# A change to a kernel

A Trainium2 kernel in raw Bass. Each change is traced through the code before it is run; then its result is given, and at the end why.

## The inputs

From the reference program:

~~~python
kernel_name = 'mk_adj_resnorm_d4_adj_256_e5f05c'
~~~

The reference program's inputs, by name, type and shape:

~~~text
x: float32 [128, 64, 256]
adj: float32 [64, 64]
L0_gnn_W1: float32 [256, 128]
L0_gnn_b1: float32 [128]
L0_gnn_W2: float32 [128, 256]
L0_gnn_b2: float32 [256]
L1_gnn_W1: float32 [512, 256]
L1_gnn_b1: float32 [512]
L1_gnn_g1: float32 [512]
L1_gnn_be1: float32 [512]
L1_gnn_W2: float32 [256, 512]
L1_gnn_b2: float32 [256]
L1_gnn_g2: float32 [256]
L1_gnn_be2: float32 [256]
L2_gnn_W_lin: float32 [256, 256]
L2_gnn_W_val: float32 [256, 256]
L2_gnn_a: float32 [4, 64]
L2_gnn_W_out: float32 [256, 256]
L2_gnn_src: int32 [512]
L2_gnn_dst: int32 [512]
L3_gnn_Wg0: float32 [256, 256]
L3_gnn_bg0: float32 [256]
L3_gnn_Wg1: float32 [256, 256]
L3_gnn_bg1: float32 [256]
L3_gnn_Wih: float32 [4, 1024, 256]
L3_gnn_Whh: float32 [4, 1024, 256]
L3_gnn_bih: float32 [4, 1024]
L3_gnn_bhh: float32 [4, 1024]
~~~

## The kernel

This version passes the check below. Parts that the changes do not touch are left out, as marked.

~~~python
from contextlib import ExitStack, contextmanager
import concourse.bass as bass
# ... lines 3 to 8 stand in the diff
AX = mybir.AxisListType.X
P = 128
N = 64
D = 256
# ... lines 13 to 15 left out
TIE = 2.0 ** -30
BIG = 1e30
ROOT2 = 2.0 ** 0.5
class Chain:
    def __init__(self, eng, sem, entries):
        self.eng, self.sem, self.entries, self.n, self.turns = eng, sem, entries, 0, 0
    def go(self, ins):
        ins.then_inc(self.sem, 1)
        self.n += 1
    def link(self, ins):
        self.go(ins)
        self.eng.wait_ge(self.sem, self.turns + self.n)
    @contextmanager
    def loop(self, count, per_turn, start=0):
        at, outer = self.n, self.turns
        self.eng.sem_inc(self.entries, 1)
        with self.eng.Fori(start, start + count) as i:
            self.turns = outer + (i - start) * per_turn
            yield i
            assert self.n - at == per_turn, (self.n - at, per_turn)
        self.n, self.turns = at + count * per_turn, outer
# ... lines 37 to 44 left out
def constant_tables():
# ... lines 46 to 48 left out
    parts = dict(eye=p == c, not_eye=p != c, below=p > c + 1, first=p == c + 1, from_first=p > c, tie=(c - p) * TIE, sub=c == p - 1, sup=c == p + 1)
# ... lines 50 to 53 left out
    return np.concatenate([parts[k].astype(np.float32) for k in TABLES], 1)
class Mem:
    def __init__(self, nc, ctx):
        self.nc, self.ctx = nc, ctx
        self.ps = ctx.enter_context(nc.psum_tensor("ps", [P, 8 * 512], F32))
    def sb(self, name, shape, dt=F32):
        return self.ctx.enter_context(self.nc.sbuf_tensor(name, shape, dt))
    def sem(self, name):
        return self.ctx.enter_context(self.nc.semaphore(name))
def scope(nc, ctx):
    held = []
    def sb(name, shape, dt=F32):
        return ctx.enter_context(nc.sbuf_tensor(name, shape, dt))
    def sem(name):
        held.append(ctx.enter_context(nc.semaphore(name)))
        return held[-1]
    def clear():
        with nc.Block() as block:
            @block.gpsimd
            def _(pool):
                for s in held:
                    pool.sem_clear(s)
    sem.clear = clear
    return sb, sem
def spectral_basis(nc, m, io):
    with ExitStack() as ctx:
        sb, sem = scope(nc, ctx)
        at, width = table_slices()
        tab = sb("tab", [N, width])
        T = {k: tab[:, a:b] for k, (a, b) in at.items()}
# ... lines 84 to 87 left out
        low = sb("low", [N, 2 * N])
        col = sb("col", [N, 64])
# ... lines 90 to 113 left out
        with nc.Block() as block:
            @block.sync
            def _(sp):
                sp.dma_start(tab[:, :], io["tables"]).then_inc(tables_in, 16)
                sp.dma_start(adj2[:, 0, :], io["adj"]).then_inc(adj_in, 16)
                sp.dma_start(adj2[:, 1, :], io["adj_t"]).then_inc(adj_in, 16)
                sp.wait_ge(tables_in, 16)
                sp.wait_ge(adj_in, 32)
                load_weights(m, io, sp)
                sp.wait_ge(bd_zero, 1)
                for h in range(2):
                    sp.dma_start(m.bd_adj[h * N:(h + 1) * N, h * N:(h + 1) * N], io["adj_t"]).then_inc(bd_adj_in, 16)
                sp.wait_ge(bd_adj_in, 32)
            @block.gpsimd
            def _(pool):
                pool.memset(m.bd_adj[:, :], 0.0).then_inc(bd_zero, 1)
                pool.wait_ge(tables_in, 16)
                pool.wait_ge(adj_in, 32)
                load_rows(m, io, pool)
                pool.memset(m.bd_u[:, :], 0.0).then_inc(bd_zero, 1)
                pool.memset(m.bd_ut[:, :], 0.0).then_inc(bd_zero, 1)
                pool.memset(m.bd_hat[:, :], 0.0).then_inc(bd_zero, 1)
            @block.scalar
            def _(act):
                act.wait_ge(sqrt_in, 1)
                act.activation(c(4, 2), c(2, 2), ACT.Sqrt).then_inc(sqrt_out, 1)
                with act.Fori(0, reflectors) as k:
                    act.wait_ge(square_out, k + 1)
                    act.activation(c(7), ps[0:N, 1536:1537], ACT.Sqrt).then_inc(sqrt_out, 1)
                with act.Fori(0, LEVELS) as l:
                    act.wait_ge(sq2_in, l * 2 + 1)
                    act.activation(c(59), c(58), ACT.Sqrt).then_inc(sq2_out, 1)
                    act.wait_ge(sq2_in, l * 2 + 2)
                    act.activation(c(59), c(58), ACT.Sqrt).then_inc(sq2_out, 1)
# ... lines 148 to 419 left out
G = 4
GROUPS = 16
TILES = G * GROUPS
ROWS = TILES * P
GR = G * P
# ... lines 425 to 443 left out
def layer_norm(nc, m, tag, out=None):
    with ExitStack() as ctx:
        sb, sem = scope(nc, ctx)
        var, root, inv, corr, shift = (sb(f"{tag}_{k}", [P, TILES]) for k in ("var", "root", "inv", "corr", "shift"))
        step, turns = sem(f"{tag}_step"), sem(f"{tag}_turns")
        var_in, root_out, scales_out = sem(f"{tag}_var_in"), sem(f"{tag}_root_out"), sem(f"{tag}_scales_out")
        even_done, odd_done, stored = sem(f"{tag}_even_done"), sem(f"{tag}_odd_done"), sem(f"{tag}_stored")
        with nc.Block() as block:
            @block.vector
            def _(dve):
                link = Chain(dve, step, turns).link
                nc.vector.tensor_scalar(var[:, :], m.mv[:, :, 1], EPS, None, ALU.add).then_inc(var_in, 1)
                dve.wait_ge(root_out, 1)
                inverse_root(nc, link, inv[:, :], root[:, :], var[:, :], corr[:, :])
                nc.vector.scalar_tensor_tensor(shift[:, :], m.mv[:, :, 0], -1.0, inv[:, :], ALU.mult, ALU.mult)\
                    .then_inc(scales_out, 1)
                with dve.Fori(0, TILES // 2) as i:
                    x = m.X[:, bass.ds(i * 2, 1), :]
                    nc.vector.tensor_scalar(x, x, m.mv[:, bass.ds(i * 2, 1), 0], inv[:, bass.ds(i * 2, 1)],
                                            ALU.subtract, ALU.mult).then_inc(even_done, 1)
            @block.scalar
            def _(act):
                act.wait_ge(var_in, 1)
                nc.scalar.activation(root[:, :], var[:, :], ACT.Sqrt).then_inc(root_out, 1)
                act.wait_ge(scales_out, 1)
                with act.Fori(0, TILES // 2) as i:
                    x = m.X[:, bass.ds(i * 2 + 1, 1), :]
                    nc.scalar.activation(x, x, ACT.Identity, bias=shift[:, bass.ds(i * 2 + 1, 1)],
                                         scale=inv[:, bass.ds(i * 2 + 1, 1)]).then_inc(odd_done, 1)
            if out is not None:
                @block.sync
                def _(sp):
                    view = out.rearrange("(t p) d -> p t d", p=P)
                    with sp.Fori(0, TILES // 8) as i:
                        sp.wait_ge(even_done, i * 4 + 4)
                        sp.wait_ge(odd_done, i * 4 + 4)
                        sp.dma_start(view[:, bass.ds(i * 8, 8), :], m.X[:, bass.ds(i * 8, 8), :]).then_inc(stored, 16)
                    sp.wait_ge(stored, 16 * (TILES // 8))
        sem.clear()
def load_rows(m, io, pool):
    rows = io["x"].rearrange("(t p) d -> p t d", p=P)
    for q in range(4):
        pool.dma_start(m.X[:, q * 16:(q + 1) * 16, :], rows[:, q * 16:(q + 1) * 16, :]).then_inc(m.x_in, 16)
# ... lines 487 to 492 stand in the diff
    mix_a = m.bd_u if first else m.bd_adj
    w1, w2 = (w["l0_w1"], w["l0_w2"]) if first else (w["l3_w0"], w["l3_w1"])
    b2 = w["l0_b2"] if first else w["l3_b1"]
    A_PS, B_PS, C_PS, D_PS = (ps[:, k * 1024:(k + 1) * 1024] for k in range(4))
    def chunked(bank):
        return bank.rearrange("p (c r) -> p c r", c=2)
    with ExitStack() as ctx:
        sb, sem = scope(nc, ctx)
# ... lines 501 to 508 left out
        xs_in, a_out, agg_in, b_out, pre_in, hid_in, c_out, mid_in, d_out, d_used = (
            sem(f"{tag}_{k}") for k in ("xs_in", "a_out", "agg_in", "b_out", "pre_in", "hid_in", "c_out", "mid_in",
                                        "d_out", "d_used"))
        ones_in, sums_out, sums_in = sem(f"{tag}_ones_in"), sem(f"{tag}_sums_out"), sem(f"{tag}_sums_in")
        step, turns = sem(f"{tag}_step"), sem(f"{tag}_turns")
        with nc.Block() as block:
            @block.gpsimd
            def _(pool):
                pool.wait_ge(m.x_in, 64)
                pool.tensor_copy(xs[:, :, :], m.X[:, 0:G, :]).then_inc(xs_in, 1)
                with pool.Fori(1, GROUPS) as i:
                    pool.wait_ge(a_out, i)
                    pool.tensor_copy(xs[:, :, :], m.X[:, bass.ds(i * G, G), :]).then_inc(xs_in, 1)
            @block.tensor
            def _(pe):
# ... lines 524 to 572 left out
            def _(act):
# ... lines 574 to 601 left out
            def _(dve):
                ch = Chain(dve, step, turns)
                if first:
                    dve.sem_inc(d_used, 1)
# ... lines 606 to 611 left out
                def bias_1(i):
                    dve.wait_ge(b_out, i + 1)
                    for h in range(2):
                        ins = nc.vector.scalar_tensor_tensor(
# ... lines 616 to 618 left out
                    ins.then_inc(pre_in, 1)
                def bias_2(i):
                    dve.wait_ge(c_out, i + 1)
                    nc.vector.tensor_tensor(mid[:, :, :], C_PS.rearrange("p (t d) -> p t d", t=G),
                                            b2[:, None, :].broadcast_to([P, G, D]), ALU.add).then_inc(mid_in, 1)
# ... lines 624 to 632 left out
                with ch.loop(GROUPS - 1, 2 * G + 1 if first else 0, start=1) as i:
                    bias_2(i - 1)
                    if first:
                        residual(i - 1)
                    else:
                        bias_1(i)
                bias_2(GROUPS - 1)
# ... lines 640 to 646 stand in the diff
    B_PS = ps[:, 1024:1024 + HC * GR]
    O_PS = [ps[:, 0:1024], ps[:, 1024:2048]]
    with ExitStack() as ctx:
        sb, sem = scope(nc, ctx)
        xs = sb("l1_xs", [P, G, D])
        hid = sb("l1_hid", [P, HC, GR])
        nrm = [sb(f"l1_nrm{s}", [P, 2, GR]) for s in range(2)]
        hstat = sb("l1_hstat", [P, HC, GROUPS, 6])
        ostat = sb("l1_ostat", [P, 2, GROUPS, 6])
        stat = sb("l1_stat", [P, G, 8])
        moments = sb("l1_moments", [P, HC + 2, 2])
        var, root, inv, corr, scale, mean, shift = (sb(f"l1_{k}", [P, HC + 2]) for k in
                                                    ("var", "root", "inv", "corr", "scale", "mean", "shift"))
        xs_in, a_out, agg_in, b_out, stats_in = (sem(f"l1_{k}") for k in ("xs_in", "a_out", "agg_in", "b_out",
                                                                          "stats_in"))
        b2_out, hid_in, c_out, out_in = (sem(f"l1_{k}") for k in ("b2_out", "hid_in", "c_out", "out_in"))
        nrm_in, turned, added = (sem(f"l1_{k}") for k in ("nrm_in", "turned", "added"))
# ... lines 664 to 669 stand in the diff
                pool.tensor_copy(xs[:, :, :], m.X[:, 0:G, :]).then_inc(xs_in, 1)
# ... lines 671 to 676 stand in the diff
                    pe.wait_ge(xs_in, i + 1)
                    for c in range(2):
                        for t in range(G):
                            mm = pe.matmul(A_PS[:, c * GR + t * P:c * GR + (t + 1) * P],
                                           xs[:, t, c * P:(c + 1) * P], m.bd_hat[:, :], start=True, stop=True)
                    mm.then_inc(a_out, 1)
                def hidden(i, done):
                    for h in range(HC):
                        if done is b_out:
                            pe.wait_ge(stats_in, i * HC + h + 1)
# ... lines 687 to 695 left out
                pe.wait_ge(agg_in, GROUPS)
                hidden(GROUPS - 1, b_out)
                def output(i):
                    for k in range(HC):
                        if k == 0:
                            pe.wait_ge(out_in, i + 1)
                        for h in range(2):
                            pe.wait_ge(hid_in, i * HC + k + 1)
# ... lines 704 to 706 left out
                pe.wait_ge(stats_in, GROUPS * HC + HC)
# ... lines 708 to 713 left out
                with pe.Fori(0, GROUPS // 2) as i:
                    for s in range(2):
# ... lines 716 to 721 left out
                        mm.then_inc(turned, 1)
            @block.scalar
            def _(act):
# ... lines 725 to 729 left out
                nc.scalar.activation(root[:, 0:HC], var[:, 0:HC], ACT.Sqrt).then_inc(root_out, 1)
                act.wait_ge(scales_in, 1)
                with act.Fori(0, GROUPS) as i:
                    for h in range(HC):
                        act.wait_ge(b2_out, i * HC + h + 1)
                        nc.scalar.activation(hid[:, h, :], B_PS[:, h * GR:(h + 1) * GR], ACT.Relu,
                                             bias=shift[:, h:h + 1], scale=scale[:, h:h + 1]).then_inc(hid_in, 1)
                act.wait_ge(var_in, 2)
                nc.scalar.activation(root[:, HC:], var[:, HC:], ACT.Sqrt).then_inc(root_out, 1)
                act.wait_ge(scales_in, 2)
                def norm_out(i, s):
                    for c in range(2):
                        ins = nc.scalar.activation(nrm[s][:, c, :], T[:, c, bass.ds(i * GR, GR)], ACT.Identity,
                                                   bias=shift[:, HC + c:HC + c + 1], scale=scale[:, HC + c:HC + c + 1])
                    ins.then_inc(nrm_in, 1)
                norm_out(0, 0)
                norm_out(1, 1)
                with act.Fori(1, GROUPS // 2) as i:
                    for s in range(2):
                        act.wait_ge(turned, i * 2 + s - 1)
                        norm_out(i * 2 + s, s)
            @block.vector
            def _(dve):
                ch = Chain(dve, step, turns)
                link = ch.link
# ... lines 755 to 766 stand in the diff
                        link(nc.vector.bn_aggr(moments[:, h, :], stats[:, h - a, :, :]))
                    q = slice(a, b)
                    ts(var[:, q], moments[:, q, 1], EPS, None, ALU.add).then_inc(var_in, 1)
                    dve.wait_ge(root_out, 1 if a == 0 else 2)
                    inverse_root(nc, link, inv[:, q], root[:, q], var[:, q], corr[:, q])
                    link(tt(scale[:, q], inv[:, q], w["l1_g"][:, q], ALU.mult))
                    link(tt(mean[:, q], moments[:, q, 0], w["l1_b"][:, q], ALU.add))
# ... lines 774 to 780 stand in the diff
                    dve.sem_inc(turns, 1)
                    for h in range(2):
                        nc.vector.bn_stats(ostat[:, h, bass.ds(i, 1), :], C_PS[:, h * GR:(h + 1) * GR])\
                            .then_inc(ostat_in, 1)
                    nc.vector.tensor_copy(T[:, :, bass.ds(i * GR, GR)], C_PS.rearrange("p (c r) -> p c r", c=2))\
                        .then_inc(out_in, 1)
                dve.wait_ge(ostat_in, GROUPS * 2)
                scales(HC, HC + 2, ostat)
                dve.sem_inc(added, 2)
                with ch.loop(GROUPS // 2, 2 * (2 * G + 1)) as i:
                    for s in range(2):
                        dve.wait_ge(turned, i * 2 + s + 1)
                        x = m.X[:, bass.ds(i * (2 * G) + s * G, G), :]
                        tt(x, O_PS[s].rearrange("p (t d) -> p t d", t=G), x, ALU.add).then_inc(added, 1)
                        dve.wait_ge(added, i * 2 + s + 3)
# ... lines 796 to 798 left out
EDGES = 512
# ... lines 800 to 804 left out
def graph_attention(nc, m, io):
    ps, w = m.ps, m.weights
    def bank(k, n=1):
        return ps[:, k * 512:(k + n) * 512]
    with ExitStack() as ctx:
        sb, sem = scope(nc, ctx)
# ... lines 811 to 813 left out
        rows = sb("rows", [P, 2, EDGES])
# ... lines 815 to 838 left out
        xs_in, turned, xt_in, q_out, v_out, xq_in, v_in, ws_in, gather_out, sum_in, leaky_in, score_out = (
# ... lines 840 to 844 left out
        staged, y_out, yt_in, o_out, added = (sem(f"l2_{k}") for k in ("staged", "y_out", "yt_in", "o_out", "added"))
        w_kept = sem("l2_w_kept")
        step, turns, pe_turns, pool_turns = (sem(f"l2_{k}") for k in ("step", "turns", "pe_turns", "pool_turns"))
        with nc.Block() as block:
            @block.sync
            def _(sp):
                sp.dma_start(ends_i[:, :, :], io["edge_ends"]).then_inc(edges_in, 16)
                sp.dma_start(rows_i[:, :, :], io["edge_rows"]).then_inc(edges_in, 16)
                sp.dma_start(log_a[:, :], io["adj_row"].broadcast_to([P, N * N])).then_inc(adj_in, 16)
            @block.gpsimd
            def _(pool):
                with pool.Fori(0, BLOCKS) as q:
                    with pool.Fori(0, BT) as t:
                        pool.wait_ge(turned, q * BT + t + 1)
                        pool.tensor_copy(xs[:, :], m.X[:, bass.ds(q * BT + t, 1), :]).then_inc(xs_in, 1)
                    pool.wait_ge(w_kept, (q + 1) * CHUNKS + 2)
                    pool.sem_inc(pool_turns, 1)
                    with pool.Fori(0, BT // 2) as i:
                        for s in range(2):
                            pool.wait_ge(y_out, q * BT + i * 2 + s + 1)
                            pool.tensor_copy(vs[s], value[:, bass.ds(i * 2 + s, 1), :]).then_inc(staged, 1)
            @block.tensor
            def _(pe):
# ... lines 868 to 975 left out
            def _(act):
# ... lines 977 to 984 left out
                with act.Fori(0, BLOCKS) as q:
# ... lines 986 to 1020 left out
                    def stage_weights(t, s):
                        act.wait_ge(y_out, q * BT + t + 1)
                        for b in range(2):
                            nc.scalar.activation(ws[s][:, :, b, :], attn[:, bass.ds(t, 1), :, :], ACT.Copy,
                                                 scale=of_batch[:, b:b + 1]).then_inc(ws_in, 1)
# ... lines 1026 to 1041 left out
            def _(dve):
                ch = Chain(dve, step, turns)
# ... lines 1044 to 1083 left out
                with ch.loop(BLOCKS, EC + 4 + CHUNKS * (soften + finish) + BT * (tile_steps + query_steps)) as q:
# ... lines 1085 to 1107 left out
                    def less_maximum(k):
# ... lines 1109 to 1119 left out
                        tt(x, x, top[:, :, None].broadcast_to([P, NODES, N]), ALU.subtract).then_inc(less_max, 1)
# ... lines 1121 to 1134 left out
                    with ch.loop(BT // 2, 2 * tile_steps) as i:
                        for s in range(2):
# ... lines 1137 to 1139 left out
                            tt(x, bank(2 * s + 1)[:, None, 0:D], x, ALU.add).then_inc(added, 1)
                            dve.wait_ge(added, u + 3)
# ... lines 1142 to 1145 left out
def window_batches(p):
    nb = P
    while nb * (N // p) > 512 or P % nb:
        nb -= 1
    return nb
def skip_lstms(nc, m, io):
# ... lines 1152 to 1171 stand in the diff
            return nb, nw, nb * nw, P // nb
        units, gates, groups = [0], [0], [0]
        for p in range(1, SKIPS + 1):
            n = shape(p)[3]
# ... lines 1176 to 1186 left out
        with nc.Block() as block:
            @block.sync
            def _(sp):
                sp.dma_start(bias2[:, 0, :], io["l3_bih"]).then_inc(bias_in, 16)
                sp.dma_start(bias2[:, 1, :], io["l3_bhh"]).then_inc(bias_in, 16)
# ... lines 1192 to 1203 stand in the diff
                    nb, nw, C, n = shape(p)
                    pe.wait_ge(wx_in, 16 * p)
# ... lines 1206 to 1221 stand in the diff
                                pe.wait_ge(wh_in, 16 * (p - 1))
                            if t:
                                pe.wait_ge(state_in, units[p - 1] + i * (2 * p) + 2 * t)
                                for q in order:
# ... lines 1226 to 1233 stand in the diff
            @block.scalar
            def _(act):
                act.sem_inc(gates_free, 2)
                act.wait_ge(bias_sum, 1)
                for p in range(1, SKIPS + 1):
                    nb, nw, C, n = shape(p)
                    with act.Fori(0, n) as i:
                        for t, c, order, u, g in each_unit(p):
                            unit = units[p - 1] + i * (2 * p) + u
                            act.wait_ge(state_in_primed, unit + 1)
                            for j, q in enumerate(order):
                                act.wait_ge(gates_out, gates[p - 1] + i * (8 * p - 2) + g + j + 1)
# ... lines 1246 to 1252 stand in the diff
                            act.wait_ge(cell_in, unit + 1)
                            nc.scalar.activation(tanh_c[c][:, 0:C], cell[:, c, 0:C], ACT.Tanh).then_inc(tanh_in, 1)
            @block.vector
            def _(dve):
# ... lines 1257 to 1267 stand in the diff
                            dve.wait_ge(gates_in, at + 2)
                            if t == 0:
                                tt(cell[:, c, 0:C], gi, gg, ALU.mult).then_inc(cell_in, 1)
                            else:
                                tt(gi, gi, gg, ALU.mult).then_inc(step, 1)
                                dve.wait_ge(gates_in, at + 3)
                                tt(gf, gf, cell[:, c, 0:C], ALU.mult).then_inc(step, 1)
                                ch.n += 2
                                dve.wait_ge(step, ch.turns + ch.n)
                                tt(cell[:, c, 0:C], gi, gf, ALU.add).then_inc(cell_in, 1)
# ... lines 1278 to 1284 stand in the diff
            def _(pool):
                pool.sem_inc(kept, 1)
                for p in range(1, SKIPS + 1):
                    nb, nw, C, n = shape(p)
# ... lines 1289 to 1298 stand in the diff
def turn_and_add(nc, m):
    ps, T = m.ps, m.T
    O_PS = [ps[:, 0:1024], ps[:, 1024:2048]]
    with ExitStack() as ctx:
# ... lines 1303 to 1326 stand in the diff
                                mm = pe.transpose(O_PS[s][:, t * D + c * P:t * D + (c + 1) * P],
                                                  fixed[s][:, c, t * P:(t + 1) * P], m.weights["eye"])
                        mm.then_inc(turned, 1)
            @block.vector
            def _(dve):
                ch = Chain(dve, step, turns)
                dve.sem_inc(added, 2)
                with ch.loop(GROUPS // 2, 2 * (2 * G + 1)) as i:
# ... lines 1335 to 1341 stand in the diff
        sem.clear()
def program(nc, io, out):
    with ExitStack() as ctx:
        m = Mem(nc, ctx)
        m.bd_u, m.bd_ut, m.bd_hat, m.bd_adj = (m.sb(k, [P, P]) for k in ("bd_u", "bd_ut", "bd_hat", "bd_adj"))
# ... lines 1347 to 1352 stand in the diff
        m.weights_in, m.x_in = m.sem("weights_in"), m.sem("x_in")
        m.weights_total = 16 * len(m.weights)
        spectral_basis(nc, m, io)
        two_products(nc, m, "l0", True)
# ... lines 1357 to 1363 stand in the diff
        with ExitStack() as inner:
            m.T = inner.enter_context(nc.sbuf_tensor("T3", [P, 2, ROWS], F32))
            two_products(nc, m, "l3", False)
            skip_lstms(nc, m, io)
            turn_and_add(nc, m)
        layer_norm(nc, m, "n3", out)
WEIGHTS = dict(l0_w1=[2, P], l0_w2=[1, D], l0_b1=[1], l0_b2=[D], eye=[P],
# ... lines 1371 to 1373 left out
def kernel(**inputs):
# ... lines 1375 to 1378 left out
    def chunks(w):
        return w.reshape(-1, P, w.shape[-1]).transpose(1, 0, 2)
# ... lines 1381 to 1384 left out
    head_vectors = np.zeros((P, 2, P), np.float32)
    for h in range(HEADS):
        head_vectors[h % 2 * N:(h % 2 + 1) * N, h // 2, h % 2] = a["L2_gnn_a"][h]
    given = dict(
        adj=a["adj"], adj_t=a["adj"].T, tables=constant_tables(), x=a["x"].reshape(ROWS, D),
        l0_w1=chunks(a["L0_gnn_W1"]), l0_w2=chunks(a["L0_gnn_W2"]), l0_b1=column(a["L0_gnn_b1"]),
        l0_b2=everywhere(a["L0_gnn_b2"]), eye=np.eye(P, dtype=np.float32),
# ... lines 1392 to 1399 stand in the diff
        l2_node=np.stack([np.where(np.arange(P) // N == b, np.arange(P) % N, -1) for b in range(2)], 1)
        .astype(np.float32),
        edge_ends=np.stack([a[k].reshape(EC, P).T for k in ("L2_gnn_src", "L2_gnn_dst")], 1),
        edge_rows=everywhere(np.stack([a["L2_gnn_src"], a["L2_gnn_dst"]])),
        l1_b=column(np.concatenate([a["L1_gnn_b1"], a["L1_gnn_b2"]])),
        l1_g=column(np.concatenate([a["L1_gnn_g1"], a["L1_gnn_g2"]])),
        l1_be=column(np.concatenate([a["L1_gnn_be1"], a["L1_gnn_be2"]])),
    )
    nc = bacc.Bacc("TRN2", target_bir_lowering=False, num_devices=1)
    io, arrays = {}, {}
    for name, v in given.items():
        v = np.ascontiguousarray(v)
# ... lines 1412 to 1417 stand in the diff
~~~

## The check

Each version is built for the chip and then run in the instruction-level simulator with its race detector on. The run must end, and the outputs must be finite and agree with the reference within bounds. A version can fail by a data race, a semaphore race, a deadlock, NaN or inf, wrong values, a read of memory that it has not written, or a refusal by the build. The simulator fills memory that was never written with NaN and refuses most reads of bytes that still belong to an earlier tile.

## Change 1, to the kernel above

~~~diff
--- before.py
+++ after.py
@@ -3,6 +3,7 @@
 from concourse import mybir
 F32 = mybir.dt.float32
 BF16 = mybir.dt.bfloat16
+F16 = mybir.dt.float16
 I32 = mybir.dt.int32
 ALU = mybir.AluOpType
 ACT = mybir.ActivationFunctionType
@@ -487,6 +488,71 @@
 def load_weights(m, io, sp):
     for k, v in m.weights.items():
         sp.dma_start(v, io[k]).then_inc(m.weights_in, 16)
+HALVES_TOP = 2.0 ** 14
+SPLITS = 3
+class WeightSplit:
+    WIDTH = 8 * D
+    SLICE = SPLITS * 2 * WIDTH // GROUPS
+    def __init__(self, nc, m, io, sb, sem):
+        self.nc, self.m, self.io = nc, m, io
+        self.raw = sb("split_raw", [P, self.WIDTH])
+        self.halves = sb("split_halves", [P, 2, self.WIDTH], F16)
+        self.extreme = sb("split_extreme", [P, 2, GROUPS])
+        self.largest = sb("split_largest", [P, 2])
+        self.every = sb("split_every", [P, P])
+        self.raw_in, self.raw_used, self.halves_in, self.stored = (
+            sem(f"split_{k}") for k in ("raw_in", "raw_used", "halves_in", "stored"))
+        self.largest_in, self.bounced, self.every_in, self.scale_in, self.step = (
+            sem(f"split_{k}") for k in ("largest_in", "bounced", "every_in", "scale_in", "step"))
+    def slot(self, s):
+        return self.raw[:, s * self.SLICE:(s + 1) * self.SLICE]
+    def loads_and_stores(self, sp):
+        weights = self.io["l3_split"]
+        for n in range(GROUPS):
+            if n > 1:
+                sp.wait_ge(self.raw_used, n - 1)
+            sp.dma_start(self.slot(n % 2), weights[:, n * self.SLICE:(n + 1) * self.SLICE]).then_inc(self.raw_in, 16)
+        sp.wait_ge(self.largest_in, 1)
+        sp.dma_start(self.io["largest"], self.largest[:, 0:1]).then_inc(self.bounced, 16)
+        sp.wait_ge(self.bounced, 16)
+        sp.dma_start(self.every[:, :], self.io["largest"].rearrange("q a -> (q a)").partition_broadcast(P))\
+            .then_inc(self.every_in, 16)
+        for n in range(SPLITS * 2):
+            sp.wait_ge(self.raw_used, GROUPS + n)
+            sp.dma_start(self.raw[:, :], weights[:, n * self.WIDTH:(n + 1) * self.WIDTH]).then_inc(self.raw_in, 16)
+            sp.wait_ge(self.halves_in, n + 1)
+            sp.dma_start(self.io["split"][n], self.halves[:, :, :]).then_inc(self.stored, 16)
+            sp.wait_ge(self.stored, 16 * (n + 1))
+    def slice_extremes(self, dve, n, s, carrier):
+        dve.wait_ge(self.raw_in, (n + 1) * 16)
+        dve.sem_inc(carrier, 1)
+        dve.tensor_reduce(self.extreme[:, 0, bass.ds(n, 1)], self.slot(s), AX, ALU.max)
+        dve.tensor_reduce(self.extreme[:, 1, bass.ds(n, 1)], self.slot(s), AX, ALU.min).then_inc(self.raw_used, 1)
+    def send_largest(self, dve, link):
+        dve.wait_ge(self.raw_used, GROUPS)
+        link(dve.tensor_reduce(self.largest[:, 0:1], self.extreme[:, 0, :], AX, ALU.max))
+        link(dve.tensor_reduce(self.largest[:, 1:2], self.extreme[:, 1, :], AX, ALU.min))
+        dve.scalar_tensor_tensor(self.largest[:, 0:1], self.largest[:, 1:2], -1.0, self.largest[:, 0:1], ALU.mult, ALU.max)\
+            .then_inc(self.largest_in, 1)
+    def find_scale(self, dve, link):
+        dve.wait_ge(self.every_in, 16)
+        link(dve.tensor_reduce(self.largest[:, 1:2], self.every[:, :], AX, ALU.max))
+        link(dve.tensor_scalar(self.largest[:, 1:2], self.largest[:, 1:2], 1e-30, 1.0 / HALVES_TOP, ALU.max, ALU.mult))
+        dve.reciprocal(self.m.split_scale[:, :], self.largest[:, 1:2]).then_inc(self.scale_in, 1)
+    def split(self, pool):
+        pool.wait_ge(self.scale_in, 1)
+        for n in range(SPLITS * 2):
+            pool.wait_ge(self.raw_in, 16 * (GROUPS + n + 1))
+            if n:
+                pool.wait_ge(self.stored, 16 * n)
+            raw, high, low = self.raw[:, :], self.halves[:, 0, :], self.halves[:, 1, :]
+            pool.tensor_scalar(raw, raw, self.m.split_scale[:, 0:1], None, ALU.mult).then_inc(self.step, 1)
+            pool.wait_ge(self.step, n * 2 + 1)
+            pool.tensor_copy(high, raw).then_inc(self.step, 1)
+            pool.wait_ge(self.step, n * 2 + 2)
+            pool.tensor_tensor(low, raw, high, ALU.subtract).then_inc(self.halves_in, 1)
+            pool.wait_ge(self.halves_in, n + 1)
+            pool.sem_inc(self.raw_used, 1)
 def two_products(nc, m, tag, first):
     ps, w = m.ps, m.weights
     heads = 1 if first else 2
@@ -640,7 +706,7 @@
                 if first:
                     residual(GROUPS - 1)
         sem.clear()
-def batch_normed(nc, m):
+def batch_normed(nc, m, io):
     ps, w, T = m.ps, m.weights, m.T
     HC = 4
     A_PS, C_PS = ps[:, 0:1024], ps[:, 0:1024]
@@ -664,6 +730,7 @@
         var_in, root_out, scales_in, ostat_in = (sem(f"l1_{k}") for k in ("var_in", "root_out", "scales_in",
                                                                           "ostat_in"))
         step, turns = sem("l1_step"), sem("l1_turns")
+        split = WeightSplit(nc, m, io, sb, sem)
         with nc.Block() as block:
             @block.gpsimd
             def _(pool):
@@ -671,6 +738,10 @@
                 with pool.Fori(1, GROUPS) as i:
                     pool.wait_ge(a_out, i)
                     pool.tensor_copy(xs[:, :, :], m.X[:, bass.ds(i * G, G), :]).then_inc(xs_in, 1)
+                split.split(pool)
+            @block.sync
+            def _(sp):
+                split.loads_and_stores(sp)
             @block.tensor
             def _(pe):
                 def mix(i):
@@ -755,12 +826,15 @@
                 tt, ts, stt = nc.vector.tensor_tensor, nc.vector.tensor_scalar, nc.vector.scalar_tensor_tensor
                 dve.wait_ge(m.weights_in, m.weights_total)
                 dve.sem_inc(stats_in, HC)
-                with dve.Fori(0, GROUPS) as i:
-                    for h in range(HC):
-                        dve.wait_ge(b_out, i * HC + h + 1)
-                        dve.sem_inc(turns, 1)
-                        nc.vector.bn_stats(hstat[:, h, bass.ds(i, 1), :], B_PS[:, h * GR:(h + 1) * GR])\
-                            .then_inc(stats_in, 1)
+                with dve.Fori(0, GROUPS // 2) as i2:
+                    for s in range(2):
+                        i = i2 * 2 + s
+                        for h in range(HC):
+                            dve.wait_ge(b_out, i * HC + h + 1)
+                            dve.sem_inc(turns, 1)
+                            nc.vector.bn_stats(hstat[:, h, bass.ds(i, 1), :], B_PS[:, h * GR:(h + 1) * GR])\
+                                .then_inc(stats_in, 1)
+                        split.slice_extremes(dve, i, s, turns)
                 dve.wait_ge(stats_in, GROUPS * HC + HC)
                 def scales(a, b, stats):
                     for h in range(a, b):
@@ -774,7 +848,9 @@
                     link(tt(shift[:, q], w["l1_b"][:, q], mean[:, q], ALU.subtract))
                     link(tt(shift[:, q], shift[:, q], scale[:, q], ALU.mult))
                     tt(shift[:, q], shift[:, q], w["l1_be"][:, q], ALU.add).then_inc(scales_in, 1)
+                split.send_largest(dve, link)
                 scales(0, HC, hstat)
+                split.find_scale(dve, link)
                 dve.sem_inc(out_in, 1)
                 with dve.Fori(0, GROUPS) as i:
                     dve.wait_ge(c_out, i + 1)
@@ -1152,20 +1228,26 @@
     ps, T = m.ps, m.T
     with ExitStack() as ctx:
         sb, sem = scope(nc, ctx)
-        wx = [sb(f"wx{s}", [P, 2, 4 * D]) for s in range(2)]
-        wh = sb("wh", [P, 2, 4 * D])
+        wx = [sb(f"wx{s}", [P, 8 * D]) for s in range(2)]
+        wh = sb("wh", [P, 8 * D])
+        scale = sb("lstm_scale", [P, 2])
         bias2 = sb("lstm_bias2", [P, 2, SKIPS * 8])
         bias = sb("lstm_bias", [P, SKIPS * 8])
         gate = [[sb(f"gate{s}{g}", [P, 512]) for g in range(4)] for s in range(2)]
         cell = sb("cell", [P, 2, 512])
         tanh_c = [gate[c][0] for c in range(2)]
-        state = [sb(f"state{s}", [P, 2, 512]) for s in range(2)]
+        state = [sb(f"state{s}", [P, 2, 2, 512], F16) for s in range(2)]
         bias_in, bias_sum = sem("lstm_bias_in"), sem("lstm_bias_sum")
         wx_in, wh_in = sem("wx_in"), sem("wh_in")
         gates_out, gates_in, gates_free = sem("lstm_gates_out"), sem("lstm_gates_in"), sem("lstm_gates_free")
         cell_in, tanh_in, state_in, kept = sem("cell_in"), sem("tanh_in"), sem("state_in"), sem("state_kept")
         state_in_primed, pool_turns = sem("state_in_primed"), sem("lstm_pool_turns")
         p_done, step, turns, pe_turns = sem("lstm_p_done"), sem("lstm_step"), sem("lstm_turns"), sem("lstm_pe_turns")
+        def split_weights(tile):
+            return tile[:, :].bitcast(F16).rearrange("p (s k m) -> p s k m", s=2, k=2)
+        def split_rows():
+            return T[:, :, :].bitcast(F16).rearrange("p k (b s n) -> p k b s n", s=2, n=N)
+        parts = ((0, 0), (0, 1), (1, 0))
         def shape(p):
             nb = window_batches(p)
             nw = N // p
@@ -1192,12 +1274,16 @@
                 for p in range(1, SKIPS + 1):
                     if p > 2:
                         sp.wait_ge(p_done, p - 2)
-                    sp.dma_start(wx[p % 2][:, :, :], io["l3_wih"][p - 1]).then_inc(wx_in, 16)
+                    source = io["l3_wx1"] if p == 1 else io["split"][(p - 2) * 2]
+                    target = wx[1][:, :].rearrange("p (k m) -> p k m", k=2) if p == 1 else \
+                        wx[p % 2][:, :].bitcast(F16).rearrange("p (s m) -> p s m", s=2)
+                    sp.dma_start(target, source).then_inc(wx_in, 16)
                     sp.wait_ge(wx_in, 16 * p)
                     if p > 1:
                         if p > 2:
                             sp.wait_ge(p_done, p - 1)
-                        sp.dma_start(wh[:, :, :], io["l3_whh"][p - 1]).then_inc(wh_in, 16)
+                        sp.dma_start(wh[:, :].bitcast(F16).rearrange("p (s m) -> p s m", s=2), io["split"][(p - 2) * 2 + 1])\
+                            .then_inc(wh_in, 16)
             @block.tensor
             def _(pe):
                 for p in range(1, SKIPS + 1):
@@ -1206,16 +1292,25 @@
                     if p > 1:
                         pe.wait_ge(kept, groups[p - 1] + 1)
                     with pe.Fori(0, n) as i:
-                        rows = T[:, :, :].rearrange("p k (b n) -> p k b n", n=N)
+                        if p == 1:
+                            rows = T[:, :, :].rearrange("p k (b n) -> p k b n", n=N)
+                            w_x = wx[1][:, :].rearrange("p (k m) -> p k m", k=2)
+                        else:
+                            rows, w_x, w_h = split_rows(), split_weights(wx[p % 2]), split_weights(wh)
                         for t, c, order, u, g in each_unit(p):
                             pe.wait_ge(gates_free, units[p - 1] + i * (2 * p) + u + 1)
                             for q in order:
                                 bank = ps[:, (c * 4 + q) * 512:(c * 4 + q) * 512 + C]
                                 col = q * D + c * P
+                                nodes = slice(t, t + (nw - 1) * p + 1, p)
                                 for k in range(2):
-                                    x = rows[:, k, bass.ds(i * nb, nb), t:t + (nw - 1) * p + 1:p]
-                                    mm = pe.matmul(bank.rearrange("p (b w) -> p b w", w=nw), wx[p % 2][:, k, col:col + P],
-                                                   x, start=k == 0, stop=k == 1 and t == 0)
+                                    for a, b in parts if p > 1 else parts[:1]:
+                                        x = rows[:, k, bass.ds(i * nb, nb), b, nodes] if p > 1 else \
+                                            rows[:, k, bass.ds(i * nb, nb), nodes]
+                                        weight = w_x[:, a, k, col:col + P] if p > 1 else w_x[:, k, col:col + P]
+                                        mm = pe.matmul(bank.rearrange("p (b w) -> p b w", w=nw), weight, x,
+                                                       start=k == 0 and a + b == 0,
+                                                       stop=t == 0 and k == 1 and (p == 1 or a == 1))
                                 if t == 0:
                                     mm.then_inc(gates_out, 1)
                             if t == 1:
@@ -1226,8 +1321,10 @@
                                     bank = ps[:, (c * 4 + q) * 512:(c * 4 + q) * 512 + C]
                                     col = q * D + c * P
                                     for k in range(2):
-                                        mm = pe.matmul(bank, wh[:, k, col:col + P], state[(t - 1) % 2][:, k, 0:C],
-                                                       start=False, stop=k == 1)
+                                        for a, b in parts:
+                                            mm = pe.matmul(bank, w_h[:, a, k, col:col + P],
+                                                           state[(t - 1) % 2][:, b, k, 0:C], start=False,
+                                                           stop=k == 1 and a == 1)
                                     mm.then_inc(gates_out, 1)
                     pe.wait_ge(state_in, units[p])
                     pe.sem_inc(p_done, 1)
@@ -1246,7 +1343,8 @@
                                 ins = nc.scalar.activation(
                                     gate[c][q][:, 0:C], ps[:, (c * 4 + q) * 512:(c * 4 + q) * 512 + C],
                                     ACT.Tanh if q == 2 else ACT.Sigmoid,
-                                    bias=bias[:, (p - 1) * 8 + q * 2 + c:(p - 1) * 8 + q * 2 + c + 1])
+                                    bias=bias[:, (p - 1) * 8 + q * 2 + c:(p - 1) * 8 + q * 2 + c + 1],
+                                    scale=scale[:, min(p, 2) - 1:min(p, 2)])
                                 ins.then_inc(gates_in, 1)
                             act.wait_ge(gates_in, gates[p - 1] + i * (8 * p - 2) + g + len(order))
                             act.sem_inc(gates_free, 1)
@@ -1257,11 +1355,14 @@
                 tt = nc.vector.tensor_tensor
                 dve.wait_ge(bias_in, 32)
                 dve.sem_inc(state_in_primed, 2)
+                ch = Chain(dve, step, turns)
+                ch.link(nc.vector.memset(scale[:, :], 1.0))
+                ch.link(nc.vector.tensor_scalar(scale[:, 1:2], m.split_scale[:, :], HALVES_TOP, None, ALU.mult))
+                ch.link(nc.vector.reciprocal(scale[:, 1:2], scale[:, 1:2]))
                 tt(bias[:, :], bias2[:, 0, :], bias2[:, 1, :], ALU.add).then_inc(bias_sum, 1)
-                ch = Chain(dve, step, turns)
                 for p in range(1, SKIPS + 1):
                     nb, nw, C, n = shape(p)
-                    with ch.loop(n, 4 * (p - 1)) as i:
+                    with ch.loop(n, 4 * (p - 1) + 4 * p) as i:
                         for t, c, order, u, g in each_unit(p):
                             gi, gf, gg, go = (gate[c][q][:, 0:C] for q in range(4))
                             unit, at = units[p - 1] + i * (2 * p) + u, gates[p - 1] + i * (8 * p - 2) + g
@@ -1278,7 +1379,10 @@
                             if t == (p - 1) % 2 and c == 0:
                                 dve.wait_ge(kept, groups[p - 1] + i + 1)
                             dve.wait_ge(tanh_in, unit + 1)
-                            tt(state[t % 2][:, c, 0:C], go, tanh_c[c][:, 0:C], ALU.mult).then_inc(state_in, 1)
+                            h, high, low = tanh_c[c][:, 0:C], *(state[t % 2][:, s, c, 0:C] for s in range(2))
+                            ch.link(nc.vector.scalar_tensor_tensor(h, go, HALVES_TOP, h, ALU.mult, ALU.mult))
+                            ch.link(nc.vector.tensor_copy(high, h))
+                            tt(low, h, high, ALU.subtract).then_inc(state_in, 1)
                             dve.wait_ge(state_in, unit + 1)
                             dve.sem_inc(state_in_primed, 1)
             @block.gpsimd
@@ -1289,10 +1393,12 @@
                     with pool.Fori(0, n) as i:
                         pool.wait_ge(state_in, units[p - 1] + (i + 1) * (2 * p))
                         pool.sem_inc(pool_turns, 1)
-                        rows = T[:, :, :].rearrange("p k (b n) -> p k b n", n=N)
+                        rows = split_rows()
                         for k in range(2):
-                            ins = pool.tensor_copy(rows[:, k, bass.ds(i * nb, nb), p - 1:p - 1 + (nw - 1) * p + 1:p],
-                                                   state[(p - 1) % 2][:, k, 0:C].rearrange("p (b w) -> p b w", w=nw))
+                            for s in range(2):
+                                ins = pool.tensor_copy(
+                                    rows[:, k, bass.ds(i * nb, nb), s, p - 1:p - 1 + (nw - 1) * p + 1:p],
+                                    state[(p - 1) % 2][:, s, k, 0:C].rearrange("p (b w) -> p b w", w=nw))
                         ins.then_inc(kept, 1)
                 pool.wait_ge(kept, groups[SKIPS] + 1)
         sem.clear()
@@ -1303,24 +1409,30 @@
         sb, sem = scope(nc, ctx)
         fixed = [sb(f"turn_fixed{s}", [P, 2, GR]) for s in range(2)]
         stat = sb("turn_stat", [P, G, 8])
-        fixed_in, turned, added, step, turns = (sem(f"turn_{k}") for k in ("fixed_in", "turned", "added", "step",
-                                                                         "turns"))
+        fixed_in, turned, added, step, turns, pool_turns = (
+            sem(f"turn_{k}") for k in ("fixed_in", "turned", "added", "step", "turns", "pool_turns"))
         with nc.Block() as block:
-            @block.scalar
-            def _(act):
-                def copy(i, s):
-                    nc.scalar.copy(fixed[s][:, :, :], T[:, :, bass.ds(i * GR, GR)]).then_inc(fixed_in, 1)
-                copy(0, 0)
-                copy(1, 1)
-                with act.Fori(1, GROUPS // 2) as i:
+            @block.gpsimd
+            def _(pool):
+                batches = GR // N
+                halves = T[:, :, :].bitcast(F16).rearrange("p k (b s n) -> p k b s n", s=2, n=N)
+                def join(i, s):
+                    for k in range(2):
+                        q = bass.ds(i * batches, batches)
+                        pool.tensor_tensor(fixed[s][:, k, :].rearrange("p (b n) -> p b n", n=N), halves[:, k, q, 0, :],
+                                           halves[:, k, q, 1, :], ALU.add).then_inc(fixed_in, 1)
+                join(0, 0)
+                join(1, 1)
+                with pool.Fori(1, GROUPS // 2) as i:
                     for s in range(2):
-                        act.wait_ge(turned, i * 2 + s - 1)
-                        copy(i * 2 + s, s)
+                        pool.wait_ge(turned, i * 2 + s - 1)
+                        pool.sem_inc(pool_turns, 1)
+                        join(i * 2 + s, s)
             @block.tensor
             def _(pe):
                 with pe.Fori(0, GROUPS // 2) as i:
                     for s in range(2):
-                        pe.wait_ge(fixed_in, i * 2 + s + 1)
+                        pe.wait_ge(fixed_in, (i * 2 + s + 1) * 2)
                         pe.wait_ge(added, i * 2 + s + 1)
                         for t in range(G):
                             for c in range(2):
@@ -1335,7 +1447,8 @@
                     for s in range(2):
                         dve.wait_ge(turned, i * 2 + s + 1)
                         x = m.X[:, bass.ds(i * (2 * G) + s * G, G), :]
-                        nc.vector.tensor_tensor(x, O_PS[s].rearrange("p (t d) -> p t d", t=G), x, ALU.add)\
+                        nc.vector.scalar_tensor_tensor(x, O_PS[s].rearrange("p (t d) -> p t d", t=G),
+                                                       1.0 / HALVES_TOP, x, ALU.mult, ALU.add)\
                             .then_inc(added, 1)
                         dve.wait_ge(added, i * 2 + s + 3)
                         row_statistics(nc, ch, m, stat, i * (2 * G) + s * G, G)
@@ -1347,6 +1460,7 @@
         m.root_deg2 = m.sb("root_deg2", [P, 1])
         m.X = m.sb("X", [P, TILES, D])
         m.mv = m.sb("mv", [P, TILES, 2])
+        m.split_scale = m.sb("split_scale", [P, 1])
         m.weights = {}
         for k, shape in WEIGHTS.items():
             m.weights[k] = m.sb(k, [P] + shape)[(slice(None),) * (1 + len(shape))]
@@ -1357,7 +1471,7 @@
         layer_norm(nc, m, "n0")
         with ExitStack() as inner:
             m.T = inner.enter_context(nc.sbuf_tensor("T1", [P, 2, ROWS], F32))
-            batch_normed(nc, m)
+            batch_normed(nc, m, io)
         layer_norm(nc, m, "n1")
         graph_attention(nc, m, io)
         layer_norm(nc, m, "n2")
@@ -1392,8 +1506,9 @@
         l1_w1=chunks(a["L1_gnn_W1"].T), l1_w2=chunks(a["L1_gnn_W2"].T),
         l3_w0=chunks(a["L3_gnn_Wg0"]), l3_w1=chunks(a["L3_gnn_Wg1"]), l3_b0=column(a["L3_gnn_bg0"]),
         l3_b1=everywhere(a["L3_gnn_bg1"]), l3_bih=column(a["L3_gnn_bih"]), l3_bhh=column(a["L3_gnn_bhh"]),
-        l3_wih=a["L3_gnn_Wih"].reshape(4, 4 * D, 2, P).transpose(0, 3, 2, 1),
-        l3_whh=a["L3_gnn_Whh"].reshape(4, 4 * D, 2, P).transpose(0, 3, 2, 1),
+        l3_wx1=chunks(a["L3_gnn_Wih"][0].T),
+        l3_split=np.concatenate([chunks(a[k][p].T).reshape(P, 8 * D) for p in range(1, 4)
+                                 for k in ("L3_gnn_Wih", "L3_gnn_Whh")], 1),
         l2_wqv=np.concatenate([chunks(a["L2_gnn_W_lin"].T), chunks(a["L2_gnn_W_val"].T)], 2),
         l2_wo=chunks(a["L2_gnn_W_out"].T), l2_a=head_vectors, adj_row=a["adj"].reshape(1, N * N),
         l2_nodes=everywhere(np.arange(N, dtype=np.float32)),
@@ -1412,6 +1527,8 @@
         arrays[f"in_{name}"] = v
         io[name] = nc.dram_tensor(f"in_{name}", v.shape, mybir.dt.from_np(v.dtype), kind="ExternalInput").ap()
     out = nc.dram_tensor("out", (ROWS, D), F32, kind="ExternalOutput").ap()
+    io["split"] = nc.dram_tensor("split", (SPLITS * 2, P, 2, 8 * D), F16, kind="Internal").ap()
+    io["largest"] = nc.dram_tensor("largest", (P, 1), F32, kind="Internal").ap()
     program(nc, io, out)
     r = run_bass_kernel_spmd(nc, [arrays], core_ids=[0])
     return r.results[0]["out"].reshape(a["x"].shape)
~~~

### Trace

1. The hunks in order.
- `F16` is added.
- `WeightSplit` is new. It has the tiles `raw` [128,2048] F32, `halves` [128,2,2048] F16, `extreme`, `largest` and `every`, and nine semaphores.
- `batch_normed` takes `io`, builds the splitter, runs `split.split` on gpsimd, and gains a sync queue.
- Its statistics loop is unrolled by two with `slice_extremes`. `send_largest` and `find_scale` sit around `scales(0, HC, hstat)`.
- `skip_lstms` makes `wx`, `wh` and `state` F16 pairs, adds `scale`, changes the DMAs and matmuls, and adds two links per unit.
- The gpsimd keep-copy writes two halves into T.
- `turn_and_add` moves the copy from ACT to a gpsimd add and doubles the `fixed_in` count. Its residual scales by 1/2^14.
- `m.split_scale`, the `l3_wx1` and `l3_split` inputs and two Internal DRAM tensors are added.

2. Sizes of the slices. `SLICE` is 3·2·2048/16 = 768, and 16·768 = 12288 = 6·2048, which is the width of `l3_split` (three p times two matrices times 2048). Slots 0 and 1 cover columns 0–1535 of `raw`. The shapes agree.

3. The load loop by hand. The lines are `if n > 1: sp.wait_ge(self.raw_used, n - 1)` and `sp.dma_start(self.slot(n % 2), ...).then_inc(self.raw_in, 16)`. For n=0 and n=1 nothing is awaited, so two DMAs are in flight on the one semaphore `raw_in`. For n=2 the queue waits for `raw_used` ≥ 1, which means slice 0 was reduced; slice 1 may still be in flight when DMA 2 is issued. In the middle, n=8 waits for 7, so slice 6 is used and DMA 7 can be outstanding. For n=15 the wait is for 14, so DMA 14 can be outstanding. Overwriting a slot is guarded: slot n%2 was last used by slice n−2, and `raw_used` ≥ n−1 covers it.

4. The consumer is `dve.wait_ge(self.raw_in, (n + 1) * 16)`. For n=0 it wants 16. Can increments other than those of DMA 0 supply it? DMA 1 also adds up to 16, in parts, with nothing ordering it behind DMA 0. The Trainium skill, in its DMA page, says completion is not FIFO per issuing engine, and that with two DMAs in flight on one semaphore a wait for 16·(k+1) can pass before DMA k has landed, so each in-flight slot needs its own semaphore. Here DMA 1's increments can fill the 16, after which `tensor_reduce(..., self.slot(0), ...)` reads bytes that DMA 0 may still be writing. The same holds at n=1 with DMA 2, and on up to n=14 with DMA 15.

5. Does any other line order the pair? The sync block runs only `split.loads_and_stores(sp)`, with no wait on `raw_in` anywhere. Elsewhere the printed code waits for totals (`adj_in` 32, `x_in` 64, `bd_adj_in` 32) or waits before the next DMA (`sp.wait_ge(wx_in, 16 * p)`). So nothing closes the suspicion: the wait can be met by different increments.

6. Second phase. The load for n waits for `raw_used` ≥ 16+n. The first 16 come from DVE, the later ones from `pool.sem_inc(self.raw_used, 1)`, which follows `halves_in` ≥ n+1. The Pool increments begin only after `scale_in`, which follows `raw_used` ≥ 16 on DVE, so the two sources are ordered. `raw_in` 16·(17+n) has a single outstanding DMA, and `stored` is awaited before the next n. This phase is clean.

7. The maximum. `send_largest` waits for `raw_used` 16 and links each reduce. `largest[:, 0:1]` goes to DRAM, `bounced` 16 orders the broadcast back, and `every_in` 16 precedes `find_scale`. It writes column 1 only, after the DMA reads have finished. The scale is 2^14/max. Pool's three operations per n wait on `step` 2n+1 and 2n+2, which match two increments per turn. None of their operands is in PSUM.

8. LSTM counts. A loop turn has 2p units. Each adds two links (4p), and the units with t>0 add two steps (4(p−1)), so `4 * (p - 1) + 4 * p` is right. The three links before the loop set `ch.n` to 3, and the later waits use that base. ACT reads `scale` after `bias_sum`, which is issued after the third link's wait.

9. LSTM layout. One batch in T is 64 F32 = 256 bytes, or two runs of 64 F16. Round p=1 reads F32 and gpsimd replaces all 64 nodes of the group after `state_in` reaches the whole unit count, so rounds p≥2 find written halves. For p=3, nw=21 writes 21 nodes and the rest keep their earlier halves. The p=1 weights stay F32 through `l3_wx1` with scale column 0 = 1.0. Later rounds divide by split_scale·2^14, which matches a state multiplied by `HALVES_TOP`.

10. Matmul flags. `start` occurs only at k=0 with a+b=0. The last part is (1,0), so `stop` with a=1 and k=1 is the final one. The recurrent products use `start=False` in the same bank. `state` high is written by a link before `low` raises `state_in`, and in-place `h` in `gate[c][0]` is safe because ACT waits for `state_in_primed`, raised after `state_in`.

11. `turn_and_add`. Each join increments `fixed_in` twice, and PE waits for 2, 4, ..., 32. The rewrite of `fixed[s]` waits for `turned` ≥ 2i+s−1, which covers tile 2i+s−2. The residual factor 1/2^14 undoes the state scale. One input is in PSUM and one in SBUF, which the Trainium skill's PSUM page allows for VectorE.

12. Space in `batch_normed` grows by about 17 KiB. The full total rests on `WEIGHTS` lines left out, so it is not formed.

13. Weighing. The arithmetic, layouts and counts hold. The one open fault is `raw_in`: DMAs n and n+1 are both outstanding while DVE waits for 16(n+1). It arises in the first trips of the statistics loop, before anything else new depends on data. A race detector that tracks which increments meet a wait should report it as a semaphore race; the data race on the slot is its consequence. The forecast is a failure by a semaphore race, with the remaining doubt in whether the simulator treats two DMAs on one queue as completing in order.

Verdict before the run: it fails with a semaphore race (chance of passing: 23 in 100).

### Result

The version failed with a semaphore race.

~~~text
SemaphoreRace: DVE (I-1642) waits for semaphore $163 split_raw_in >= 16, which can be met by SP (I-1224) (incremented it to 16) and also by SP (I-1225) (incremented it to 32): on hardware the wait may pass after either.
~~~

## Trying a fix

Steps 3 and 4 found this. I-1642 is DVE's first `wait_ge(self.raw_in, ...)`, for 16 on $163 `split_raw_in`; I-1224 and I-1225 are, by their order, the SP loads of slots 0 and 1. Each slot needs its own semaphore, which keeps two loads in flight.

~~~diff
--- before.py
+++ after.py
@@ -505,4 +505,5 @@
         self.largest_in, self.bounced, self.every_in, self.scale_in, self.step = (
             sem(f"split_{k}") for k in ("largest_in", "bounced", "every_in", "scale_in", "step"))
+        self.slot_in = [sem(f"split_slot_in{s}") for s in range(2)]
     def slot(self, s):
         return self.raw[:, s * self.SLICE:(s + 1) * self.SLICE]
@@ -512,5 +513,6 @@
             if n > 1:
                 sp.wait_ge(self.raw_used, n - 1)
-            sp.dma_start(self.slot(n % 2), weights[:, n * self.SLICE:(n + 1) * self.SLICE]).then_inc(self.raw_in, 16)
+            sp.dma_start(self.slot(n % 2), weights[:, n * self.SLICE:(n + 1) * self.SLICE])\
+                .then_inc(self.slot_in[n % 2], 16)
         sp.wait_ge(self.largest_in, 1)
         sp.dma_start(self.io["largest"], self.largest[:, 0:1]).then_inc(self.bounced, 16)
@@ -525,5 +527,5 @@
             sp.wait_ge(self.stored, 16 * (n + 1))
     def slice_extremes(self, dve, n, s, carrier):
-        dve.wait_ge(self.raw_in, (n + 1) * 16)
+        dve.wait_ge(self.slot_in[s], (n - s) * 8 + 16)
         dve.sem_inc(carrier, 1)
         dve.tensor_reduce(self.extreme[:, 0, bass.ds(n, 1)], self.slot(s), AX, ALU.max)
@@ -543,5 +545,5 @@
         pool.wait_ge(self.scale_in, 1)
         for n in range(SPLITS * 2):
-            pool.wait_ge(self.raw_in, 16 * (GROUPS + n + 1))
+            pool.wait_ge(self.raw_in, 16 * (n + 1))
             if n:
                 pool.wait_ge(self.stored, 16 * n)
~~~

With n = 2·i2 + s, DVE waits for 16·(i2 + 1) on the slot's own semaphore, and load n + 2 is issued only after `raw_used` shows slice n reduced, so one load per semaphore is outstanding. `raw_in` now counts only the six full loads, 16 to 96. Two more semaphores are held and cleared by the scope. The main risk is a later fault in the LSTM, or its accuracy, which the first stop hid; the printed counts there hold. Chance of passing: 80 in 100.

The patched version passed the check.

The run bears out the pair that the cause names, and no second fault appeared; the patched version was not run on a chip. The patch cures the fault: each wait counts one slot's loads only, and the next load of that slot is issued after the reduce that followed the wait. Both slots may still load at once. It gives up nothing of the change and costs two semaphores. The printed lines show no other place to mend.

## Why change 1 failed

The rule is in the Trainium skill's DMA page: the 16 increments of one DMA come from engines that finish independently, so with two DMAs in flight on one semaphore a wait for 16·(k+1) can pass before DMA k has landed.

Before the change the statistics loop read only PSUM that `b_out` guarded, and no DMA ran beside it.

A chip could be harmed too: the first `tensor_reduce` could read stale bytes of slot 0 and yield a wrong maximum (not run).

The trace in hindsight. Steps 3 and 4 decided it. Step 5 is right that nothing orders the pair. Step 12 left the full total of space open, because it rests on left-out lines. The result settles step 13's doubt: two DMAs on one queue are not taken as completing in order. Steps 6 to 11 found no second fault, and the run of the patched version showed none. It keeps the lines they examined, except that Pool's wait on `raw_in` is now for 16·(n+1), because the slices no longer count there.

To carry over. When several DMAs raise one semaphore, check for each wait whether a DMA that it does not count can add increments before the wait has passed and while a DMA that it counts is still outstanding. A guard on the reuse of each of two slots does not order one slot's increments behind the other's.
